# Splitting the first query and key weight chunk into a front and a rest, with a matching reorder of the opening loads, splits and projection matmuls

A Trainium2 kernel in raw Bass, reviewed for correctness before it was run.

## The reference

~~~python
import numpy as np
import jax
import jax.numpy as jnp
def _softmax(x, axis=-1):
    return jax.nn.softmax(x, axis=axis)
def _gelu(x):
    return jax.nn.gelu(x, approximate=True)
def _silu(x):
    return jax.nn.silu(x)
def _sigmoid(x):
    return jax.nn.sigmoid(x)
def _layernorm(x, axis=-1, eps=1e-05):
    m = jnp.mean(x, axis=axis, keepdims=True)
    v = jnp.var(x, axis=axis, keepdims=True)
    return (x - m) / jnp.sqrt(v + eps)
def _scatter_add(tgt, idx, src, axis=0):
    return tgt.at[idx].add(src)
def _segment_sum(src, seg, n):
    return jax.ops.segment_sum(src, seg, n)
kernel_name = 'mk_cond_resid_d1_seqx_r2_6301cc'
def setup_inputs(seed: int=0):
    np.random.seed(seed)
    _w = jnp.asarray
    def _rec_inputs():
        import jax
        import jax.numpy as jnp
        _rk = jax.random.key(seed)
        x = -0.0002928 + 1 * jax.random.normal(jax.random.fold_in(_rk, 1), (8, 512, 512), jnp.float32)
        _lenS = 512 - jax.random.randint(jax.random.fold_in(_rk, 7), (8,), 0, max(1, 512 // 4) + 1, jnp.int32)
        _lenS2 = 512 - jax.random.randint(jax.random.fold_in(_rk, 8), (8,), 0, max(1, 512 // 4) + 1, jnp.int32)
        cond_1024 = 0.0061147 + 1.02565 * jax.random.normal(jax.random.fold_in(_rk, 11), (8, 512), jnp.float32)
        return (x, cond_1024)
    x, cond_1024 = _rec_inputs()
    def _L0_cond_setup():
        import jax, jax.numpy as jnp
        import numpy as np
        D_MODEL = 512
        NUM_HEADS = 16
        HEAD_DIM = D_MODEL // NUM_HEADS
        def _split_heads(t):
            B, S, _ = t.shape
            return t.reshape(B, S, NUM_HEADS, HEAD_DIM).transpose(0, 2, 1, 3)
        key = jax.random.key(seed)
        ks = jax.random.split(key, 8)
        B, S = (4, 512)
        scale = 1.0 / np.sqrt(D_MODEL)
        return {'x': jax.random.normal(ks[0], (B, S, D_MODEL), jnp.float32), 'tokens': jax.random.normal(ks[1], (B, 1, D_MODEL), jnp.float32), 'Wq': jax.random.normal(ks[2], (D_MODEL, D_MODEL), jnp.float32) * scale, 'bq': jnp.zeros((D_MODEL,), jnp.float32), 'Wk': jax.random.normal(ks[3], (D_MODEL, D_MODEL), jnp.float32) * scale, 'bk': jnp.zeros((D_MODEL,), jnp.float32), 'Wv': jax.random.normal(ks[4], (D_MODEL, D_MODEL), jnp.float32) * scale, 'bv': jnp.zeros((D_MODEL,), jnp.float32)}
    _L0_cond_all = _L0_cond_setup()
    _L0_cond_in = {k: v for k, v in _L0_cond_all.items() if k in ('Wq', 'bq', 'Wk', 'bk', 'Wv', 'bv')}
    del _L0_cond_all
    return {'x': x, 'cond_1024': cond_1024, 'L0_cond_Wq': _L0_cond_in['Wq'], 'L0_cond_bq': _L0_cond_in['bq'], 'L0_cond_Wk': _L0_cond_in['Wk'], 'L0_cond_bk': _L0_cond_in['bk'], 'L0_cond_Wv': _L0_cond_in['Wv'], 'L0_cond_bv': _L0_cond_in['bv']}
def reference(x, cond_1024, L0_cond_Wq, L0_cond_bq, L0_cond_Wk, L0_cond_bk, L0_cond_Wv, L0_cond_bv):
    import jax
    import jax.numpy as jnp
    def _L0_cond_ref(x, tokens, Wq, bq, Wk, bk, Wv, bv):
        import jax, jax.numpy as jnp
        import numpy as np
        D_MODEL = 512
        NUM_HEADS = 16
        HEAD_DIM = D_MODEL // NUM_HEADS
        def _split_heads(t):
            B, S, _ = t.shape
            return t.reshape(B, S, NUM_HEADS, HEAD_DIM).transpose(0, 2, 1, 3)
        Q = _split_heads(x @ Wq.T + bq)
        K = _split_heads(x @ Wk.T + bk)
        V = _split_heads(x @ Wv.T + bv)
        tQ = _split_heads(tokens @ Wq.T + bq)
        tK = _split_heads(tokens @ Wk.T + bk)
        cQ = Q + tQ
        cK = K + tK
        scores = jnp.einsum('bhqd,bhkd->bhqk', cQ, cK) / jnp.sqrt(jnp.float32(HEAD_DIM))
        attn = jax.nn.softmax(scores, axis=-1)
        out = jnp.einsum('bhqk,bhkd->bhqd', attn, V)
        B, H, S, hd = out.shape
        return out.transpose(0, 2, 1, 3).reshape(B, S, D_MODEL)
    x = x + _L0_cond_ref(x, cond_1024[:, None, :], L0_cond_Wq, L0_cond_bq, L0_cond_Wk, L0_cond_bk, L0_cond_Wv, L0_cond_bv)
    return x
_drawn_inputs = setup_inputs
def setup_inputs(seed=0):
    import zlib
    import numpy as np
    out = dict(_drawn_inputs(seed))
    spreads = {'L0_cond_bq': (0.0, 0.38), 'L0_cond_bk': (0.0, 0.8), 'L0_cond_bv': (0.0, 0.1)}
    factors = {}
    for name, (base, spread) in spreads.items():
        noise = np.random.default_rng([zlib.crc32(name.encode()), seed]).standard_normal(out[name].shape)
        drawn = base * np.exp(spread * noise) if base else spread * noise
        out[name] = jnp.asarray(drawn.astype(out[name].dtype))
    for name, factor in factors.items():
        out[name] = (out[name] * factor).astype(out[name].dtype)
    return out
~~~

## The kernel before

This version passed the check below.

Parts that the change does not touch are left out, as marked.

~~~python
from contextlib import ExitStack
import concourse.bass as bass
from concourse import mybir
F32 = mybir.dt.float32
F32R = mybir.dt.float32r
ALU = mybir.AluOpType
ACT = mybir.ActivationFunctionType
AXX = mybir.AxisListType.X
P = 128
B, S, D = 8, 512, 512
H, HD = 16, 32
KC = D // P
G = B * KC
NSLOT = 3
NB = 2
SLOTS = 16
SCALE = float(HD) ** -0.5
FIN = 4
HALF = S // 2
WARM, V_AHEAD, Q_LO_BEHIND, OPENING = 4, 8, 22, 25
FIRST_ORDER = ((0, 0, 6), (1, 0, 3), (0, 6, 12), (1, 3, 12))
FIRST_MAXIMA = (0, 1, 1, 1, 2, 1, 1, 1, 1, 1, 1, 1, 1, 1, 1, 1)
MAX_LEAD = 9
FIRST_PROJ = (1, 2, 3, 3, 3, 3, 3, 2, 2, 2, 2, 2, 2, 2, 2, 2)
PROJ = (1, 1, 2, 2, 3, 3, 3, 3, 3, 3, 3, 2, 2, 2, 2, 1)
VALUES_AT, TOTALS_BEHIND = 1, 1
TURN_AT = 8
V_AT, X_COND_AT, X_AT, Q_HI_AT, K_HI_AT = 6, 2, 4, 10, 16
Q_LO_AT, K_LO_AT = 11, 17
FINISH_AT = (1, 1, 1, 1)
SUMS_AT = (4, 6)
BIAS_AT = 3
EARLY = 7
MAXIMA = ((1, 1, 1, 2, 1, 0, 2, 0, 1, 1, 1, 1, 2, 1, 0, 2),
          (1, 1, 2, 1, 1, 1, 0, 2, 0, 2, 0, 2, 1, 1, 1, 1),
          (1, 2, 2, 2, 0, 2, 0, 2, 0, 1, 1, 2, 1, 1, 1, 1),
          (1, 1, 1, 1, 2, 0, 0, 1, 0, 2, 1, 1, 0, 2, 1, 1),
          (1, 0, 1, 1, 1, 1, 1, 1, 0, 1, 1, 0, 1, 0, 0, 1),
          (1, 1, 0, 1, 1, 1, 0, 1, 1, 1, 0, 0, 0, 0, 0, 0))
LATE = (("q", 28), ("k", 28), ("q", 29), ("k", 29), ("q", 30), ("k", 30), ("q", 31), ("k", 31),
        ("v", 28), ("v", 29), ("v", 30), ("v", 31))
LATE_PROJ = ((1, 0, 3, 4, 4, 3, 3, 3, 0, 4, 1, 2, 3, 1, 2, 4),
             (0, 0, 4, 0, 4, 4, 1, 5, 1, 3, 1, 3, 2, 1, 1, 1),
             (2, 1, 5, 2, 4, 3, 2, 4, 4, 0, 3, 3, 1, 2, 1, 1),
             (1, 0, 1, 2, 4, 1, 5, 3, 1, 3, 2, 1, 2, 3, 1, 1),
             (1, 2, 1, 2, 0, 0, 0, 0, 0, 0, 0, 0, 0, 0, 0, 0))
LATE_HI = ((4, 10), (15, 22), (31, 34), (39, 43))
LATE_LO = ((5, 13), (16, 24), (32, 34), (40, 47))
LATE_V = (50, 57, 67, 69)
END_VALUES_AT = ((5, 13), (15,), (3, 7))
END_TURN_AT = 5
END_SUMS_AT = 11
POOL_ADDS = 2
END_BANKS = ((1, 7, 3), (2, 12, 4))
LAST_EARLY = (0, 1)
LAST_ORDER = (0, 2, 3)
def cond_attention(nc, xT, condT, wqT, wkT, wvT, biasT, outT):
    with ExitStack() as ctx:
        def sb(name, shape, dt=F32):
            return ctx.enter_context(nc.sbuf_tensor(name, shape, dt))
        def sem(name):
            return ctx.enter_context(nc.semaphore(name))
# ... lines 63 to 65 left out
        A = sb("A", [P, 4, S])
        room = nc.sbuf_base
        sb("weights", [P, 6, KC, D])
        after = room + 4 * 4 * KC * D
        Wh = nc.alloc_sbuf_tensor_at("Wh", [P, 2, KC, D], F32R, offset=room)
        Wl = nc.alloc_sbuf_tensor_at("Wl", [P, 2, KC, D], F32R, offset=room + 4 * 2 * KC * D)
        Wvh = nc.alloc_sbuf_tensor_at("Wvh", [P, KC, D], F32R, offset=after)
        Wvl = nc.alloc_sbuf_tensor_at("Wvl", [P, KC, D], F32R, offset=after + 4 * KC * D)
        Pt2 = nc.alloc_sbuf_tensor_at("Pt2", [P, KC, 4, S], F32, offset=room)
        A2 = nc.alloc_sbuf_tensor_at("A2", [P, 4, S], F32, offset=after)
        ends = nc.alloc_sbuf_tensor_at("ends", [P, 4, S], F32, offset=after + 4 * KC * D)
        Xh = sb("Xh", [P, 2, KC, S], F32R)
        Xl = sb("Xl", [P, 2, KC, S], F32R)
        V = sb("V", [P, 2, KC, D])
        xr = sb("xr", [P, 2, S])
        hi = sb("hi", [P, 2, S], F32R)
        lo = sb("lo", [P, 2, S], F32R)
        res = sb("res", [P, S])
        rr = sb("rr", [P, S])
        ot = sb("ot", [P, S])
        rc = sb("rc", [P, 16])
        mf = sb("mf", [P, 2, 16])
        mx = sb("mx", [P, 2, 32], F32R)
        mt = sb("mt", [P, 2, 32])
        ones = sb("ones", [P, HD])
        cond = sb("cond", [P, KC, B])
        cT = sb("cT", [P, KC, 32])
        sel = sb("sel", [P, 32])
        part_sums = sb("part_sums", [P, 2, 4, 16])
        bqk = sb("bqk", [P, 3, KC])
        b2 = sb("b2", [P, 2, KC])
        vb = sb("vb", [P, KC, B])
        bank = [ctx.enter_context(nc.psum_tensor(f"bank{i}", [P, 512], F32)) for i in range(8)]
        MXB = bank[0:2]
        STB = bank[2:4]
        OB = bank[4:6]
        RB = bank[6:8]
        d_c = sem("d_c")
        d_b = sem("d_b")
        d_w = [[sem(f"d_w{i}{kc}") for kc in range(KC)] for i in range(3)]
        d_x0 = [sem(f"d_x0{kc}") for kc in range(KC)]
        d_x = [sem(f"d_x{i}") for i in range(2)]
        d_st = [[sem(f"d_st{i}{qk}") for qk in range(2)] for i in range(NSLOT + 1)]
        d_mr = [sem(f"d_mr{i}") for i in range(2)]
        d_ks = sem("d_ks")
        d_res = sem("d_res")
        d_res_last = sem("d_res_last")
        d_out = sem("d_out")
        p_sel = sem("p_sel")
        p_ks = sem("p_ks")
        p_cT = sem("p_cT")
        p_w = sem("p_w")
        p_x = sem("p_x")
        p_mh = sem("p_mh")
        p_ml = sem("p_ml")
        p_a = sem("p_a")
        a_tc = sem("a_tc")
        a_w = sem("a_w")
        a_wv = sem("a_wv")
        a_x = sem("a_x")
        a_xc = sem("a_xc")
        a_hi = sem("a_hi")
        a_v = sem("a_v")
        a_e = sem("a_e")
        v_c = sem("v_c")
        v_z = sem("v_z")
        v_b2 = sem("v_b2")
        v_vb = sem("v_vb")
        v_w = sem("v_w")
        v_x = sem("v_x")
        v_lo = sem("v_lo")
        v_mx = sem("v_mx")
        v_mt = sem("v_mt")
        v_s = sem("v_s")
        v_f = sem("v_f")
        v_a = sem("v_a")
        v_mh = sem("v_mh")
        v_ml = sem("v_ml")
        a_rb = sem("a_rb")
        v_h = sem("v_h")
        p_h = sem("p_h")
        t_tc = sem("t_tc")
        t_vb = sem("t_vb")
        t_pj = sem("t_pj")
        t_vj = sem("t_vj")
        t_mx = sem("t_mx")
        t_st = sem("t_st")
        t_pv = sem("t_pv")
        t_l = sem("t_l")
        wdram = [wqT, wkT, wvT]
        wraw = [Pt[:, 0, :, :], Pt[:, 1, :, :], V[:, 1, :, :]]
        xraw = Pt[:, 3, :, :]
        turns = {}
        AHEAD = {("q", 1): STB[0], ("k", 1): STB[1]}
        def ring_bank(use):
            return AHEAD[use] if use in AHEAD else RB[turns[use] % NB]
        def freed(use):
            kind, g = use
            return {"q": (v_lo, 2 * g + 1), "k": (v_lo, 2 * g + 2), "v": (a_v, g + 1)}[kind]
        def v_bank():
            return ring_bank(("v", G - 1))
        def other_bank():
            return ring_bank(("v", G - 2))
        st_bank_of, st_bank_before, last_use = [], [], [-4, -3, -2, -1]
        for u in range(SLOTS * G):
            n = 2
            for i, slot, banks in END_BANKS:
                if u >= SLOTS * (G - 4 + i) + slot:
                    n = banks
# ... lines 175 to 188 left out
        def parts_before(g):
            return {0: None, 1: None, 2: 0}.get(g, g - 1)
        def stack_home(g):
            if g < G - 4:
# ... lines 193 to 211 left out
        def out_rows(g):
            return ends[:, g - (G - 4), :] if g >= G - 4 else ot[:, :]
        def st_unit(g, kc, j):
            return SLOTS * g + 4 * kc + j + 1
        def finished(g, i):
            return FIN * g + i
        def due(t, n, at, ahead, first=0):
            g = t - at // SLOTS + ahead
            return g if n == at % SLOTS and first <= g < G else None
        def projected(t, n, at, late_at):
            for g in (t + 3, t + 2):
                if 3 <= g < G - 4 and SLOTS * (g - 3) + at == SLOTS * t + n:
                    return g
            for g, slot in enumerate(late_at, G - 4):
                if SLOTS * (G - EARLY) + slot == SLOTS * t + n:
                    return g
            return None
        def tensor_program(e):
            order = []
            def take(use):
                if use in AHEAD:
                    return ring_bank(use)
                turns[use] = len(order)
                order.append(use)
                if len(order) > NB:
                    e.wait_ge(*freed(order[-1 - NB]))
                return ring_bank(use)
            def x_wait(b, kc):
                if b == 0:
                    e.wait_ge(v_x, kc + 1)
                else:
                    e.wait_ge(p_x, KC * (b - 1) + kc + 1)
            def project_qk(qk, g, n):
                b, c = divmod(g, KC)
                kc, i = divmod(n, 3)
                use = ("qk"[qk], g)
                if n == 0:
                    take(use)
                if g == 0 and kc > 1:
                    i = (0, 2, 1)[i]
                if b == 0 and kc == 0:
                    weights_wait(qk, c, i)
                if g == 0 and qk == 0 and i < 2:
                    e.wait_ge((a_x, v_x)[i], kc + 1)
                if b >= 1 and c == 0 and qk == 0 and i == 0:
                    x_wait(b, kc)
                w, x = ((Wh, Xh), (Wh, Xl), (Wl, Xh))[i]
                m = e.matmul(ring_bank(use)[:, :], w[:, qk, c, kc * P:(kc + 1) * P], x[:, b % 2, kc, :],
                             start=(n == 0), stop=(n == 11))
                if n == 11:
                    m.then_inc(t_pj, 1)
            def weights_wait(qk, c, i):
                if i == 0:
                    e.wait_ge(a_w, 2 * c + qk + 1)
                elif i == 2 and c < 2:
                    e.wait_ge(v_w, 2 * c + qk + 1)
                elif i == 2:
                    e.wait_ge(p_w, KC + 2 * (c - 2) + qk + 1)
            def warm_up():
                e.wait_ge(v_c, 1)
                for i in range(WARM):
                    e.matmul(MXB[0][:, 0:256], res[:, 0:P], res[:, 0:256], start=True, stop=True)
            def condition():
                e.wait_ge(p_cT, 1)
                for kc in range(KC):
                    e.wait_ge(d_w[2][kc], 16)
                for kc in range(KC):
                    m = e.matmul(OB[1][32 * kc:32 * kc + 32, :], cT[:, kc, :], wraw[2][:, kc, :], start=True, stop=True)
                m.then_inc(t_tc, 1)
            def condition_sum(bk):
                e.wait_ge(p_sel, 5)
                e.wait_ge(a_tc, 1)
                for c in range(KC):
                    for j in range(4):
                        m = e.matmul(bk[32 * j:32 * j + 32, 32 + c * B:32 + (c + 1) * B],
                                     rr[:, c * P + 32 * j:c * P + 32 * j + 32], sel[:, 0:B], start=True, stop=True)
                m.then_inc(t_vb, 1)
            def project_v(g, n):
                b, c = divmod(g, KC)
# ... lines 291 to 303 left out
            def project(kind, g, n):
                if kind == "v":
                    project_v(g, n)
                else:
                    project_qk("qk".index(kind), g, n)
            def maxima(u, total=None):
                g, m = divmod(u, SLOTS)
                qc, j = divmod(m, 4)
                q, k = stacked(0, g), stacked(1, g)
                if u >= 2:
                    e.wait_ge(v_mx, u - 1)
                if total is not None:
                    e.wait_ge(v_f, finished(total, 1))
                if m == 0:
# ... lines 318 to 389 left out
            warm_up()
            for qk, n0, n1 in FIRST_ORDER:
                for n in range(n0, n1):
                    project_qk(qk, 0, n)
# ... lines 394 to 406 left out
            for k, g, n in first[done:]:
                project(k, g, n)
            u, held = OPENING, None
            for t in range(G):
                i = t - (G - 3)
# ... lines 412 to 417 left out
                for n in range(SLOTS):
# ... lines 419 to 426 left out
                    for m in range(maxima_at(t, n)):
                        if m > 0:
                            for k, g, p in todo[:1]:
                                project(k, g, p)
                            todo = todo[1:]
                        maxima(u, held)
                        u, held = u + 1, None
                    for k, g, p in todo:
                        project(k, g, p)
                    if i < 0 and n == VALUES_AT and t >= 1:
                        values(t - 1, range(TOTALS_BEHIND))
                        if t >= 2:
                            e.wait_ge(v_mx, u - 1)
                            totals(t - 2, MXB[u % 2])
                            held = t - 2
                        values(t - 1, range(TOTALS_BEHIND, KC))
                        if t == 1:
                            condition_sum(OB[1])
                    elif i < 0:
                        pass
                    elif i == 0 and n == END_VALUES_AT[i][0]:
                        values(t - 1, (0, 1, 2, 3) if len(END_VALUES_AT[i]) == 1 else (0, 1))
                    elif n == END_VALUES_AT[i][0]:
                        values(t - 1, (0,))
                        end_totals(t - 3)
                        values(t - 1, (1, 2, 3) if len(END_VALUES_AT[i]) == 1 else (1,))
                    elif n in END_VALUES_AT[i] and t < G - 1:
                        values(t - 1, (2, 3))
                    elif n in END_VALUES_AT[i]:
                        values(t - 1, (2,))
                        end_totals(G - 3)
                        values(t - 1, (3,))
                    if t == G - 1 and n == END_SUMS_AT:
                        values(G - 1, LAST_EARLY)
                        last_sums(G - 2, (0,) + tuple(range(POOL_ADDS + 1, KC)))
            last_sums(G - 1, LAST_ORDER)
            values(G - 1, tuple(range(len(LAST_EARLY), KC)))
        def scalar_program(e):
            def w_hi(qk, c):
                e.wait_ge(d_w[qk][c], 16)
                e.activation(Wh[:, qk, c, :], wraw[qk][:, c, :], ACT.Copy).then_inc(a_w, 1)
            def wv_hi(kc):
                e.wait_ge(d_w[2][kc], 16)
                e.activation(Wvh[:, kc, :], wraw[2][:, kc, :], ACT.Copy).then_inc(a_wv, 1)
            def x0_hi(kc):
                e.wait_ge(d_x0[kc], 16)
                e.activation(Xh[:, 0, kc, :], xraw[:, kc, :], ACT.Identity, bias=cond[:, kc, 0:1]).then_inc(a_x, 1)
            def x_cond(b, kc):
                n = KC * (b - 1) + kc
                x = xr[:, n % 2, :]
                e.wait_ge(d_x[n % 2], 16 * (n // 2 + 1))
                e.activation(x, x, ACT.Identity, bias=cond[:, kc, b:b + 1]).then_inc(a_xc, 1)
            def x_hi(b, kc):
                n = KC * (b - 1) + kc
                e.wait_ge(a_xc, n + 1)
                if b >= 2 and kc == 0:
                    e.wait_ge(t_pj, 2 * KC * (b - 1))
                    e.wait_ge(t_vj, KC * (b - 1))
                e.activation(Xh[:, b % 2, kc, :], xr[:, n % 2, :], ACT.Copy).then_inc(a_x, 1)
            def copy_part():
                e.wait_ge(t_tc, 1)
                e.activation(rr[:, :], OB[1][:, :], ACT.Copy).then_inc(a_tc, 1)
            def qk_hi(qk, g):
                b, c = divmod(g, KC)
                e.wait_ge(t_pj, 2 * g + qk + 1)
                if qk == 0 and g == 0:
                    e.wait_ge(v_b2, 1)
                if (before := parts_before(g)) is not None:
                    stack_landed(e, qk, before)
                e.activation(hi_part(qk, g), ring_bank(("qk"[qk], g))[:, :], ACT.Identity,
                             bias=b2[:, qk, c:c + 1]).then_inc(a_hi, 1)
            def v_copy(g):
                b, c = divmod(g, KC)
                e.wait_ge(t_vj, g + 1)
                if b >= 2 and c == 0:
                    e.wait_ge(t_pv, KC * KC * (b - 1))
                e.activation(V[:, b % 2, c, :], ring_bank(("v", g))[:, :], ACT.Copy).then_inc(a_v, 1)
            def exps(g, n):
                kc, j = divmod(n, 4)
                u = SLOTS * g + n
                if n == 0 and g == G - 3:
                    e.wait_ge(t_pj, 2 * G)
                elif j == 0 and g >= 1 and g != G - 3:
                    before = g - 1 if g < G - 3 else g - 2
                    e.wait_ge(t_pv, KC * before + kc + 1)
                    e.wait_ge(p_a, 3 * before + max(kc, 1))
                if g == 0 and j == 3 and kc < 2:
                    e.wait_ge(p_w, KC + 3 + kc)
                e.wait_ge(t_st, u + 1)
                e.activation(exponentials(g)[:, kc, j, :], st_bank(u)[:, :], ACT.Exp, scale=SCALE).then_inc(a_e, 1)
            e.dma_start(cond[:, :, :], condT).then_inc(d_c, 16)
            e.wait_ge(v_c, 1)
            e.activation(rc[:, :], res[:, 0:16], ACT.Copy)
            e.wait_ge(d_c, 16)
            x0_hi(0)
            w_hi(0, 0)
            x0_hi(1)
            w_hi(1, 0)
            x0_hi(2)
            x0_hi(3)
            w_hi(0, 1)
            qk_hi(0, 0)
            w_hi(1, 1)
            wv_hi(0)
            qk_hi(1, 0)
            for kc in range(1, KC):
                wv_hi(kc)
            qk_hi(0, 1)
            qk_hi(1, 1)
            copy_part()
            w_hi(0, 2)
            w_hi(1, 2)
            v_copy(0)
            for kc in (0, 1):
                x_cond(1, kc)
                x_hi(1, kc)
            v_copy(1)
            w_hi(0, 3)
            w_hi(1, 3)
            v_copy(2)
            x_cond(1, 2)
            x_hi(1, 2)
            qk_hi(0, 2)
            e.wait_ge(v_mt, 1)
            rows = stacked(0, 0)[96:98, :, :].rearrange("h j (q a i) -> h (j q) a i", a=4, i=32)
            for a in (2, 3):
                e.dma_start(rows[:, :, a, :].bitcast(F32), mt[32 * a:32 * a + 32, 0, :]).then_inc(d_mr[0], 16)
            qk_hi(1, 2)
            for t in range(G):
                for n in range(SLOTS):
                    exps(t, n)
                    if (g := projected(t, n, V_AT, LATE_V)) is not None:
                        v_copy(g)
                    if (g := due(t, n, X_COND_AT, 3, 3)) is not None and g + KC < G:
                        x_cond(g // KC + 1, g % KC)
                    if (g := due(t, n, X_AT, 3, 3)) is not None and g + KC < G:
                        x_hi(g // KC + 1, g % KC)
                    if (g := projected(t, n, Q_HI_AT, [at[0] for at in LATE_HI])) is not None:
                        qk_hi(0, g)
                    if (g := projected(t, n, K_HI_AT, [at[1] for at in LATE_HI])) is not None:
                        qk_hi(1, g)
            g = G - 1
            b, c = divmod(g, KC)
            half = res_rows(g)[:, 0:HALF]
            e.wait_ge(d_res_last, 64)
            e.activation(half, half, ACT.Identity, bias=vb[:, c, b:b + 1]).then_inc(a_rb, 1)
            e.wait_ge(p_h, 1)
            e.dma_start(outT[b, c * P:(c + 1) * P, 0:HALF], out_rows(g)[:, 0:HALF]).then_inc(d_out, 16)
        def vector_program(e):
            def w_lo(qk, c):
                e.wait_ge(a_w, 2 * c + qk + 1)
                e.tensor_tensor(Wl[:, qk, c, :], wraw[qk][:, c, :], Wh[:, qk, c, :].bitcast(F32),
                                ALU.subtract).then_inc(v_w, 1)
            def x0_lo(kc):
                e.wait_ge(a_x, kc + 1)
                e.scalar_tensor_tensor(Xl[:, 0, kc, :], xraw[:, kc, :], cond[:, kc, 0:1], Xh[:, 0, kc, :].bitcast(F32),
                                       ALU.add, ALU.subtract).then_inc(v_x, 1)
            def no_maxima(sl):
                e.memset(Qs[96:128, sl, :, :].bitcast(F32), 0.0).then_inc(v_z, 1)
            def value_bias(bk):
                e.wait_ge(t_vb, 1)
                e.tensor_tensor(vb[:, :, :], bqk[:, 2, :].unsqueeze(2).to_broadcast([P, KC, B]),
                                bk[:, 32:32 + KC * B].rearrange("p (c b) -> p c b", b=B), ALU.subtract).then_inc(v_vb, 1)
            def qk_lo(qk, g):
                b, c = divmod(g, KC)
                if qk == 0 and g == 0:
                    e.wait_ge(v_b2, 1)
                e.wait_ge(a_hi, 2 * g + qk + 1)
                if (before := parts_before(g)) is not None:
                    stack_landed(e, qk, before)
                e.scalar_tensor_tensor(lo_part(qk, g), ring_bank(("qk"[qk], g))[:, :], b2[:, qk, c:c + 1],
                                       hi_part(qk, g).bitcast(F32), ALU.add, ALU.subtract).then_inc(v_lo, 1)
            def row_maxima(u):
                g, m = divmod(u, SLOTS)
                qc, j = divmod(m, 4)
                if m == 0 and g >= 2:
                    e.wait_ge(p_ml, g - 1)
                if m == 0 and g == G - 1:
                    e.wait_ge(a_v, G - 1)
                to = other_bank() if g == G - 1 else mf[:, g % 2, :]
                e.wait_ge(t_mx, u + 1)
                e.reduce_max(to[:, 4 * j + qc:4 * j + qc + 1], MXB[u % 2][:, :], AXX).then_inc(v_mx, 1)
            def last_parts():
                e.wait_ge(v_mx, SLOTS * G)
                e.wait_ge(v_mt, G - 2)
                m, g = other_bank()[:, 0:16], G - 1
                e.tensor_copy(mx[:, g % 2, 0:16], m).then_inc(v_mh, 1)
                e.wait_ge(v_mh, 1)
                e.tensor_tensor(mx[:, g % 2, 16:32], m, mx[:, g % 2, 0:16].bitcast(F32),
                                ALU.subtract).then_inc(v_ml, 1)
            def maxima_turned(g):
                if g < G - 1:
# ... lines 619 to 650 left out
                            rc[:, :].unsqueeze(2).to_broadcast([P, 16, 32])).then_inc(v_f, 1)
            def normalised(g):
                O = o_bank(g)
                e.wait_ge(v_f, finished(g, 2))
                e.wait_ge(t_pv, KC * (g + 1))
                e.tensor_tensor(O[:, :], O[:, :], rr[:, :], ALU.mult).then_inc(v_f, 1)
            def added(g):
                O = o_bank(g)
                b, c = divmod(g, KC)
                e.wait_ge(v_f, finished(g, 3))
                if g == 0:
                    e.wait_ge(v_vb, 1)
                if g < G - 4:
                    e.wait_ge(d_res, 16 * (g + 1))
                else:
                    e.wait_ge(d_res_last, 64)
                if 1 <= g < G - 4:
                    e.wait_ge(d_out, 16 * g)
                e.scalar_tensor_tensor(out_rows(g), O[:, :], vb[:, c, b:b + 1], res_rows(g),
                                       ALU.add, ALU.add).then_inc(v_f, 1)
            def last_finished():
                g = G - 1
                O, out = o_bank(g), out_rows(g)
                b, c = divmod(g, KC)
                e.wait_ge(v_f, finished(g, 2))
                e.wait_ge(t_pv, KC * (g + 1))
                e.tensor_tensor(out[:, 0:HALF], O[:, 0:HALF], rr[:, 0:HALF], ALU.mult).then_inc(v_h, 1)
                e.tensor_tensor(O[:, HALF:S], O[:, HALF:S], rr[:, HALF:S], ALU.mult).then_inc(v_f, 1)
                e.wait_ge(v_f, finished(g, 3))
                e.wait_ge(d_res_last, 64)
                e.scalar_tensor_tensor(out[:, HALF:S], O[:, HALF:S], vb[:, c, b:b + 1], res_rows(g)[:, HALF:S],
                                       ALU.add, ALU.add).then_inc(v_f, 1)
            e.memset(res[:, 0:256], 0.0).then_inc(v_c, 1)
            e.memset(cT[:, :, :], 0.0).then_inc(v_c, 1)
            e.memset(ones[:, :], 1.0).then_inc(v_c, 1)
            no_maxima(0)
            e.wait_ge(d_c, 16)
            x0_lo(0)
            w_lo(0, 0)
            x0_lo(1)
            w_lo(1, 0)
            x0_lo(2)
            x0_lo(3)
            e.wait_ge(d_b, 16)
            e.tensor_tensor(b2[:, :, :], bqk[:, 0:2, :], bqk[:, 0:2, :], ALU.add).then_inc(v_b2, 1)
            w_lo(0, 1)
            qk_lo(0, 0)
            w_lo(1, 1)
            qk_lo(1, 0)
            no_maxima(1)
            qk_lo(0, 1)
            no_maxima(2)
            qk_lo(1, 1)
            for u in range(OPENING):
                row_maxima(u)
                if u == SLOTS + 3:
                    maxima_turned(0)
                if u == Q_LO_BEHIND:
                    qk_lo(0, 2)
            qk_lo(1, 2)
            u = OPENING
            for t in range(G - 1):
                for n in range(SLOTS):
                    if (t, n) == (1, BIAS_AT):
                        value_bias(OB[1])
                    for _ in range(maxima_at(t, n)):
                        row_maxima(u)
                        u += 1
                    if t < G - 2 and (g := due(t, n, TURN_AT if t < G - 3 else END_TURN_AT, 1, 1)) is not None:
                        maxima_turned(g)
                    if (g := projected(t, n, Q_LO_AT, [at[0] for at in LATE_LO])) is not None:
                        qk_lo(0, g)
                    if t < G - 3 and (g := due(t, n, FINISH_AT[0], -2)) is not None:
                        sums_inverted(g, MXB[u % 2])
                    if t < G - 3 and (g := due(t, n, FINISH_AT[1], -2)) is not None:
                        inverse_turned(g)
                    if t < G - 3 and (g := due(t, n, FINISH_AT[2], -2)) is not None:
                        normalised(g)
                    if t < G - 3 and (g := due(t, n, FINISH_AT[3], -2)) is not None:
                        added(g)
                    if (g := projected(t, n, K_LO_AT, [at[1] for at in LATE_LO])) is not None:
                        qk_lo(1, g)
                    if t < G - 3 and (g := due(t, n, SUMS_AT[0], -1)) is not None:
                        key_sums(g, 0)
                    if t < G - 3 and (g := due(t, n, SUMS_AT[1], -1)) is not None:
                        key_sums(g, 1)
            def finish(g):
# ... lines 738 to 758 left out
        def pool_program(e):
            def w_lo(c):
                for qk in (0, 1):
                    e.wait_ge(a_w, 2 * c + qk + 1)
                    e.tensor_tensor(Wl[:, qk, c, :], wraw[qk][:, c, :], Wh[:, qk, c, :].bitcast(F32),
                                    ALU.subtract).then_inc(p_w, 1)
            def x_lo(b, kc):
                n = KC * (b - 1) + kc
                e.wait_ge(a_x, KC + n + 1)
                e.tensor_tensor(Xl[:, b % 2, kc, :], xr[:, n % 2, :], Xh[:, b % 2, kc, :].bitcast(F32),
                                ALU.subtract).then_inc(p_x, 1)
            def parts(g):
                e.wait_ge(v_mx, SLOTS * (g + 1))
# ... lines 772 to 775 left out
                e.tensor_tensor(mx[:, g % 2, 16:32], mf[:, g % 2, :], mx[:, g % 2, 0:16].bitcast(F32),
                                ALU.subtract).then_inc(p_ml, 1)
            def add(g, kc):
                if kc == 1 and g == 0:
# ... lines 780 to 801 left out
                e.memset(Ks[96:128, sl, :, :].bitcast(F32), -1.0).then_inc(p_ks, 1)
            e.wait_ge(p_ks, NSLOT)
            e.wait_ge(d_c, 16)
            e.wait_ge(v_c, 2)
            e.tensor_copy(cT[:, :, 0:B], cond[:, :, :]).then_inc(p_cT, 1)
            for kc in range(KC):
                e.wait_ge(a_wv, kc + 1)
                e.tensor_tensor(Wvl[:, kc, :], wraw[2][:, kc, :], Wvh[:, kc, :].bitcast(F32),
                                ALU.subtract).then_inc(p_w, 1)
            w_lo(2)
            x_lo(1, 0)
            x_lo(1, 1)
            parts(0)
            w_lo(3)
            x_lo(1, 2)
            for t in range(G - 3):
                if t >= 1:
                    add(t - 1, 3)
                b, kc = divmod(t + 3, KC)
                if b + 1 < B:
                    x_lo(b + 1, kc)
                parts(t + 1)
                add(t, 1)
                add(t, 2)
            parts(G - 2)
            add(G - 4, 3)
            add(G - 3, 1)
            add(G - 3, 2)
            add(G - 3, 3)
            for kc in range(1, POOL_ADDS + 1):
                add(G - 2, kc)
            half = out_rows(G - 1)[:, 0:HALF]
            e.wait_ge(a_rb, 1)
            e.wait_ge(v_h, 1)
            e.tensor_tensor(half, half, res_rows(G - 1)[:, 0:HALF], ALU.add).then_inc(p_h, 1)
        def sync_program(e):
            def w(i, n):
                e.dma_start(wraw[i][:, n, :], wdram[i][n]).then_inc(d_w[i][n], 16)
            def load_x0(kc):
                e.dma_start(xraw[:, kc, :], xT[0, kc * P:(kc + 1) * P, :]).then_inc(d_x0[kc], 16)
            def stack(qk, g):
                sl, _ = stack_home(g)
                dst = stacked(qk, g)
                if g >= NSLOT and g != G - 4 and qk == 0:
                    e.wait_ge(t_st, SLOTS * (stack_before(g) + 1))
                if g >= NSLOT and g != G - 4 and qk == 0:
                    e.dma_start(dst[96:98, :, :].bitcast(F32),
                                dst[98:100, :, :].bitcast(F32)).then_inc(d_st[sl][qk], 16)
                e.wait_ge(a_hi, 2 * g + qk + 1)
                for r in ((0, 1), (0, 2))[qk]:
                    e.dma_start(dst[r:96:3, :, :].bitcast(F32),
                                hi_part(qk, g).bitcast(F32)).then_inc(d_st[sl][qk], 16)
                e.wait_ge(v_lo, 2 * g + qk + 1)
                r = (2, 1)[qk]
                e.dma_start(dst[r:96:3, :, :].bitcast(F32),
                            lo_part(qk, g).bitcast(F32)).then_inc(d_st[sl][qk], 16)
            def maxima_rows(g):
                if g >= NSLOT and g != G - 4:
                    e.wait_ge(t_st, SLOTS * (stack_before(g) + 1))
                e.wait_ge(v_mt, g + 1)
                rows = stacked(0, g)[96:98, :, :].rearrange("h j (q a i) -> h (j q) a i", a=4, i=32)
                for a in range(4 if g > 0 else 2):
                    e.dma_start(rows[:, :, a, :].bitcast(F32),
                                mt[32 * a:32 * a + 32, g % 2, :]).then_inc(d_mr[g % 2], 16)
            def load_x(b, kc):
                n = KC * (b - 1) + kc
                if n >= 2:
                    e.wait_ge(p_x, n - 1)
                e.dma_start(xr[:, n % 2, :], xT[b, kc * P:(kc + 1) * P, :]).then_inc(d_x[n % 2], 16)
            def load_res(g):
                b, c = divmod(g, KC)
                if g >= G - 4:
                    for qk in (0, 1):
                        stack_landed(e, qk, G - 1)
                elif g >= 1:
                    e.wait_ge(v_f, finished(g - 1, FIN))
                e.dma_start(res_rows(g), xT[b, c * P:(c + 1) * P, :]).then_inc(d_res if g < G - 4 else d_res_last, 16)
            def store(g):
                b, c = divmod(g, KC)
                e.wait_ge(v_f, finished(g, FIN))
                e.dma_start(outT[b, c * P:(c + 1) * P, :], out_rows(g)).then_inc(d_out, 16)
            load_x0(0)
            w(0, 0)
            load_x0(1)
            w(1, 0)
            load_x0(2)
            load_x0(3)
            e.dma_start(bqk[:, :, :], biasT).then_inc(d_b, 16)
            w(0, 1)
            w(1, 1)
            for n in range(KC):
                w(2, n)
            stack(0, 0)
            stack(1, 0)
            w(0, 2)
            w(1, 2)
            load_x(1, 0)
            load_x(1, 1)
            stack(0, 1)
            stack(1, 1)
            w(0, 3)
            w(1, 3)
            load_x(1, 2)
            load_x(1, 3)
            maxima_rows(0)
            stack(0, 2)
            stack(1, 2)
            for t in range(G - 3):
                b, kc = divmod(t + 3, KC)
                if b + 1 < B and t >= 1:
                    load_x(b + 1, kc)
                if t >= 2:
                    load_res(t - 2)
                if 1 <= t <= G - EARLY:
                    stack(0, t + 2)
                    stack(1, t + 2)
                if t >= 2:
                    store(t - 2)
                if t == G - EARLY:
                    e.wait_ge(t_pj, 2 * (G - KC))
                    e.wait_ge(t_vj, G - KC)
                    e.dma_start(Xl[96:128, 0, :, :].bitcast(F32), Ks[96:128, 0, :, :].bitcast(F32)).then_inc(d_ks, 16)
                    e.dma_start(Xh[98:128, 0, :, :].bitcast(F32), Qs[98:128, 0, :, :].bitcast(F32)).then_inc(d_ks, 16)
                    e.dma_start(Xh[96:98, 0, :, :].bitcast(F32), Qs[98:100, 0, :, :].bitcast(F32)).then_inc(d_ks, 16)
                if t >= G - EARLY:
# ... lines 927 to 960 left out
def kernel(x, cond_1024, L0_cond_Wq, L0_cond_bq, L0_cond_Wk, L0_cond_bk, L0_cond_Wv, L0_cond_bv):
# ... lines 962 to 981 left out
    args = [nc.dram_tensor(n, a.shape, mybir.dt.from_np(a.dtype), kind="ExternalInput").ap()
            for n, a in arrays.items()]
    out = nc.dram_tensor("outT", (B, D, S), F32, kind="ExternalOutput").ap()
# ... lines 985 to 988 left out
~~~

## The change

The first projection group is meant to start sooner. The Q and K weight chunk for group 0 is loaded and split into its hi and lo parts in two pieces: the first 256 columns, which feed contraction chunks 0 and 1, and then the other 256. New semaphores `d_wf`, `a_wf` and `v_wf` carry the front piece. The opening matmuls alternate Q and K one contraction chunk at a time, so that TensorE consumes pieces in roughly the order in which they arrive.

~~~diff
--- before.py
+++ after.py
@@ -17,9 +17,10 @@
 SCALE = float(HD) ** -0.5
 FIN = 4
 HALF = S // 2
 WARM, V_AHEAD, Q_LO_BEHIND, OPENING = 4, 8, 22, 25
-FIRST_ORDER = ((0, 0, 6), (1, 0, 3), (0, 6, 12), (1, 3, 12))
+FIRST_ORDER = ((0, 0, 3), (1, 0, 3), (0, 3, 6), (1, 3, 6), (0, 6, 9), (1, 6, 9), (0, 9, 12), (1, 9, 12))
+FRONT = 2 * P
 FIRST_MAXIMA = (0, 1, 1, 1, 2, 1, 1, 1, 1, 1, 1, 1, 1, 1, 1, 1)
 MAX_LEAD = 9
 FIRST_PROJ = (1, 2, 3, 3, 3, 3, 3, 2, 2, 2, 2, 2, 2, 2, 2, 2)
 PROJ = (1, 1, 2, 2, 3, 3, 3, 3, 3, 3, 3, 2, 2, 2, 2, 1)
@@ -102,8 +103,9 @@
         RB = bank[6:8]
         d_c = sem("d_c")
         d_b = sem("d_b")
         d_w = [[sem(f"d_w{i}{kc}") for kc in range(KC)] for i in range(3)]
+        d_wf = [sem(f"d_wf{i}") for i in range(2)]
         d_x0 = [sem(f"d_x0{kc}") for kc in range(KC)]
         d_x = [sem(f"d_x{i}") for i in range(2)]
         d_st = [[sem(f"d_st{i}{qk}") for qk in range(2)] for i in range(NSLOT + 1)]
         d_mr = [sem(f"d_mr{i}") for i in range(2)]
@@ -121,8 +123,9 @@
         p_a = sem("p_a")
         a_tc = sem("a_tc")
         a_w = sem("a_w")
         a_wv = sem("a_wv")
+        a_wf = sem("a_wf")
         a_x = sem("a_x")
         a_xc = sem("a_xc")
         a_hi = sem("a_hi")
         a_v = sem("a_v")
@@ -132,8 +135,9 @@
         v_b2 = sem("v_b2")
         v_vb = sem("v_vb")
         v_w = sem("v_w")
         v_x = sem("v_x")
+        v_wf = sem("v_wf")
         v_lo = sem("v_lo")
         v_mx = sem("v_mx")
         v_mt = sem("v_mt")
         v_s = sem("v_s")
@@ -246,11 +250,13 @@
                 kc, i = divmod(n, 3)
                 use = ("qk"[qk], g)
                 if n == 0:
                     take(use)
-                if g == 0 and kc > 1:
+                if g == 0 and kc > 0:
                     i = (0, 2, 1)[i]
-                if b == 0 and kc == 0:
+                if g == 0 and kc == 0 and i != 1:
+                    e.wait_ge((a_wf, None, v_wf)[i], qk + 1)
+                if (g == 0 and kc == 2) or (b == 0 and c > 0 and kc == 0):
                     weights_wait(qk, c, i)
                 if g == 0 and qk == 0 and i < 2:
                     e.wait_ge((a_x, v_x)[i], kc + 1)
                 if b >= 1 and c == 0 and qk == 0 and i == 0:
@@ -461,11 +467,15 @@
                         last_sums(G - 2, (0,) + tuple(range(POOL_ADDS + 1, KC)))
             last_sums(G - 1, LAST_ORDER)
             values(G - 1, tuple(range(len(LAST_EARLY), KC)))
         def scalar_program(e):
+            def front_hi(qk):
+                e.wait_ge(d_wf[qk], 16)
+                e.activation(Wh[:, qk, 0, 0:FRONT], wraw[qk][:, 0, 0:FRONT], ACT.Copy).then_inc(a_wf, 1)
             def w_hi(qk, c):
+                n = FRONT if c == 0 else 0
                 e.wait_ge(d_w[qk][c], 16)
-                e.activation(Wh[:, qk, c, :], wraw[qk][:, c, :], ACT.Copy).then_inc(a_w, 1)
+                e.activation(Wh[:, qk, c, n:D], wraw[qk][:, c, n:D], ACT.Copy).then_inc(a_w, 1)
             def wv_hi(kc):
                 e.wait_ge(d_w[2][kc], 16)
                 e.activation(Wvh[:, kc, :], wraw[2][:, kc, :], ACT.Copy).then_inc(a_wv, 1)
             def x0_hi(kc):
@@ -518,12 +528,14 @@
             e.wait_ge(v_c, 1)
             e.activation(rc[:, :], res[:, 0:16], ACT.Copy)
             e.wait_ge(d_c, 16)
             x0_hi(0)
+            front_hi(0)
+            front_hi(1)
+            x0_hi(1)
+            x0_hi(2)
             w_hi(0, 0)
-            x0_hi(1)
             w_hi(1, 0)
-            x0_hi(2)
             x0_hi(3)
             w_hi(0, 1)
             qk_hi(0, 0)
             w_hi(1, 1)
@@ -572,11 +584,16 @@
             e.activation(half, half, ACT.Identity, bias=vb[:, c, b:b + 1]).then_inc(a_rb, 1)
             e.wait_ge(p_h, 1)
             e.dma_start(outT[b, c * P:(c + 1) * P, 0:HALF], out_rows(g)[:, 0:HALF]).then_inc(d_out, 16)
         def vector_program(e):
+            def front_lo(qk):
+                e.wait_ge(a_wf, qk + 1)
+                e.tensor_tensor(Wl[:, qk, 0, 0:FRONT], wraw[qk][:, 0, 0:FRONT], Wh[:, qk, 0, 0:FRONT].bitcast(F32),
+                                ALU.subtract).then_inc(v_wf, 1)
             def w_lo(qk, c):
+                n = FRONT if c == 0 else 0
                 e.wait_ge(a_w, 2 * c + qk + 1)
-                e.tensor_tensor(Wl[:, qk, c, :], wraw[qk][:, c, :], Wh[:, qk, c, :].bitcast(F32),
+                e.tensor_tensor(Wl[:, qk, c, n:D], wraw[qk][:, c, n:D], Wh[:, qk, c, n:D].bitcast(F32),
                                 ALU.subtract).then_inc(v_w, 1)
             def x0_lo(kc):
                 e.wait_ge(a_x, kc + 1)
                 e.scalar_tensor_tensor(Xl[:, 0, kc, :], xraw[:, kc, :], cond[:, kc, 0:1], Xh[:, 0, kc, :].bitcast(F32),
@@ -685,12 +702,14 @@
             e.memset(ones[:, :], 1.0).then_inc(v_c, 1)
             no_maxima(0)
             e.wait_ge(d_c, 16)
             x0_lo(0)
+            front_lo(0)
+            front_lo(1)
+            x0_lo(1)
+            x0_lo(2)
             w_lo(0, 0)
-            x0_lo(1)
             w_lo(1, 0)
-            x0_lo(2)
             x0_lo(3)
             e.wait_ge(d_b, 16)
             e.tensor_tensor(b2[:, :, :], bqk[:, 0:2, :], bqk[:, 0:2, :], ALU.add).then_inc(v_b2, 1)
             w_lo(0, 1)
@@ -836,8 +855,12 @@
             e.tensor_tensor(half, half, res_rows(G - 1)[:, 0:HALF], ALU.add).then_inc(p_h, 1)
         def sync_program(e):
             def w(i, n):
                 e.dma_start(wraw[i][:, n, :], wdram[i][n]).then_inc(d_w[i][n], 16)
+            def front(i):
+                e.dma_start(wraw[i][:, 0, 0:FRONT], wdram[i][0][:, 0:FRONT]).then_inc(d_wf[i], 16)
+            def rest(i):
+                e.dma_start(wraw[i][:, 0, FRONT:D], wdram[i][0][:, FRONT:D]).then_inc(d_w[i][0], 16)
             def load_x0(kc):
                 e.dma_start(xraw[:, kc, :], xT[0, kc * P:(kc + 1) * P, :]).then_inc(d_x0[kc], 16)
             def stack(qk, g):
                 sl, _ = stack_home(g)
@@ -880,12 +903,14 @@
                 b, c = divmod(g, KC)
                 e.wait_ge(v_f, finished(g, FIN))
                 e.dma_start(outT[b, c * P:(c + 1) * P, :], out_rows(g)).then_inc(d_out, 16)
             load_x0(0)
-            w(0, 0)
+            front(0)
+            front(1)
             load_x0(1)
-            w(1, 0)
             load_x0(2)
+            rest(0)
+            rest(1)
             load_x0(3)
             e.dma_start(bqk[:, :, :], biasT).then_inc(d_b, 16)
             w(0, 1)
             w(1, 1)
~~~

## The check

The check is the build for the chip, then a run in the instruction-level simulator with its race detector on. The run must end, and the outputs must be finite and agree with the reference within bounds. The ways it can end:

A. it passes
B. a data race: two accesses to the same memory (SBUF, PSUM or DRAM) that nothing orders, a PSUM bank conflict among them
C. a semaphore race: a wait that different increments can meet, or an increment or clear that is not ordered with a wait and can change what the wait sees
D. deadlock or hang: instructions wait on each other for ever, whether the build finds the cycle, the simulator stops, or the run times out
E. NaN or inf turns up in an output or on the way
F. wrong values: finite, but they differ from the reference by more than the check allows
G. a read of memory that was never written or still holds another tile's data, or an access out of bounds
H. the build refuses the kernel: no space, an operand or instruction that the hardware rules do not allow, or a check of the builder such as low-precision accumulation
I. the chip stops the program with an error

## The review, before the run

**Column split against use.** The matmul reads `w[:, qk, c, kc * P:(kc + 1) * P]`. With `FRONT = 2 * P`, kc 0 and 1 lie in columns 0:256, and kc 2 and 3 in 256:512. `front_hi`/`front_lo` and `w_hi`/`w_lo` with `n = FRONT if c == 0` tile 0:512 with no gap and no overlap. For c > 0, `n` is 0 and the old full-width operation remains.

**Waits on TensorE, group 0.**
- At kc 0, i=0 waits `a_wf >= qk+1` and i=2 waits `v_wf >= qk+1`. i=1 reuses Wh, already waited for, and the `None` entry is never used because of `i != 1`.
- At kc 1, the same front pieces are already covered by program order.
- At kc 2, `weights_wait(qk, 0, i)` asks `a_w >= qk+1` at i=0 and `v_w >= qk+1` at i=2. The order is now 0, 2, 1, so each wait precedes its first use.
- At kc 3, kc 2 covers it.
- Groups 1 to 3 keep their waits through `b == 0 and c > 0 and kc == 0`.

**X waits.** Of the Q and K projections of group 0, only Q waits on `a_x` and `v_x`, so K needs Q to go first at kc 0, 1 and 3. The new `FIRST_ORDER` gives Q n0..n1 before K n0..n1 in all four pairs. This is safe.

**Counts.**
- `a_wf` and `v_wf` reach 1 for Q and 2 for K, each from a single engine in order.
- `a_w` still runs 1, 2 for c=0 and 3, 4 for c=1. `v_w` ends at 4 as before.
- `d_w[0][0]` and `d_w[1][0]` get one 16 from `rest`. Each `d_wf[i]` gets one 16 from `front`.
- No semaphore has two DMAs in flight. Four more semaphores bring the visible total to about 79.

**Deadlock.**
- Scalar runs x0_hi(0), front 0, front 1, x0_hi(1), x0_hi(2), w_hi(0,0), w_hi(1,0), x0_hi(3), w_hi(0,1), then `qk_hi(0, 0)`, which waits `t_pj >= 1`.
- Q's n=11 needs `a_x` 4, `v_x` 4, `a_w` 2 and `v_w` 2, because K's kc 2 stands before it. All of these come from scalar and vector work before either engine waits on a projection.
- Vector follows the same order as scalar, so each of its waits refers to an earlier scalar operation.
- Sync issues every one of its loads involved before its first wait, in `stack(0, 0)`.
- Q's n=11 still comes before K's, so the meaning of `t_pj` 1 and 2 is kept.

**PSUM.** Q0 takes `RB[0]` and K0 takes `RB[1]`. Neither has to wait in `take`, since two uses do not exceed NB=2. The groups interleave more finely but sit in different banks, so neither `start` disturbs the other; the Trainium skill's PSUM page confines the clearing to one bank. The earlier version also interleaved them.

**Reuse of raw memory.** `wraw` aliases Pt, and `exps(0, 0)` and `exps(0, 4)` overwrite the c=0 weights. Vector's reads in `front_lo` are ordered by `v_wf` to TensorE, then `t_st` to scalar. Its reads in `w_lo` go through `v_w`, still waited for before group 0 finishes. The loading DMAs are ordered by scalar's own `d_wf` and `d_w` waits. The xraw path through `v_x` is unchanged. The later overlay of Wh/Wl by Pt2 stays behind `t_pj >= 2 * G`.

**Concurrent access inside one tensor.** Scalar may write Wh 256:512 while vector and TensorE read 0:256. The byte ranges are disjoint and contiguous in each partition.

**Shapes and dtypes.** `wdram[i][0][:, 0:FRONT]` is [128, 256] against an equal destination, given that `wdram[i][n]` already matches a [128, 512] slice. The host packing is not shown. Outputs stay F32R.

**Numerics.** Only the addition order at kc 1 changes (lo-weight before lo-x), which is a rounding-level difference.

Least trusted is the moved weight wait, `(g == 0 and kc == 2)`. It holds because FRONT is exactly two chunks and the permutation puts i=0 first; both are true here.

Chances: A 93%, B 2%, C 1%, D 1%, E 0.5%, F 1%, G 0.5%, H 0.9%, I 0.1%.

Forecast: A.

## The result

The version passed the check. It also gave the right result on a Trainium2 chip.

## Which parts matter

Each of these was run through the same check:

- the change without its part at lines 465 to 525 (from `def w_hi(qk, c):`) of the kernel before: deadlocked ("DeadlockException: Deadlock detected! / simulate(): machine quiescent with 26 timeline(s) still parked — deadlock: /   core 0 I-4537: parked on SemWait { wait: SyncWait { sync_type: semaphore, id: 173, ant_name: Some("t_pj"), wait_mode: sem_ge_imm, wait_value: Some(1), wait_reg: None }, receive_overhead_ns: 4 }")
- the change without its part at lines 840 to 888 (from `def load_x0(kc):`) of the kernel before: deadlocked ("DeadlockException: Deadlock detected! / simulate(): machine quiescent with 34 timeline(s) still parked — deadlock: /   core 0 I-4525: parked on SemWait { wait: SyncWait { sync_type: semaphore, id: 114, ant_name: Some("d_wf0"), wait_mode: sem_ge_imm, wait_value: Some(16), wait_reg: None }, receive_overhead_ns: 8 }")

## Why

**The split is exact.** The projection reads `w[:, qk, c, kc * P:(kc + 1) * P]`. With `FRONT = 2 * P`, chunks kc 0 and 1 lie in columns 0:256 and kc 2 and 3 in 256:512. The DMAs (`front`, `rest`) and both splits (`front_hi`/`w_hi`, `front_lo`/`w_lo` with `n = FRONT if c == 0 else 0`) cut at the same column. For c > 0 they stay full width.

**TensorE waits for each half before its first use.**
- At kc 0 the line `e.wait_ge((a_wf, None, v_wf)[i], qk + 1)` covers i=0 (Wh) and i=2 (Wl). Chunk kc 1 reads the same front pieces later on the same engine.
- At kc 2 `(g == 0 and kc == 2)` calls `weights_wait`, which asks `a_w` and `v_w` for `qk + 1`. Chunk kc 3 follows it.
- The permutation `(0, 2, 1)` starts with i=0, so the Wh wait precedes both uses of Wh.
- Of the Q and K projections of group 0, only Q waits on `a_x` and `v_x`. In each pair of `FIRST_ORDER` Q precedes K, so K inherits those waits.

**The counts agree.** `a_wf` and `v_wf` each reach 1 for Q and 2 for K, from one engine in order. `a_w` still gives 1 and 2 for chunk c=0, then 3 and 4 for c=1. Each `d_wf[i]` receives 16 once, and `d_w[0][0]` and `d_w[1][0]` receive 16 once from `rest`. Vector reads raw weights after `a_wf` or `a_w`, which scalar raises only after its own DMA wait.

**Nothing waits in a circle.** The order on scalar is x0_hi(0), front 0, front 1, x0_hi(1), x0_hi(2), both rests, x0_hi(3), w_hi(0, 1), then `qk_hi(0, 0)`, the first wait on `t_pj`. Q's n=11 needs `a_x` 4 and `v_x` 4, and K's kc 2 before it needs `a_w` 2 and `v_w` 2. All come from work ahead of that wait. Sync issues its loads involved before `stack(0, 0)`.

**PSUM.** Q0 takes `RB[0]` and K0 `RB[1]`, so the finer interleaving never has two open groups in one bank.

**What the runs with a part left out decide.**
- Without the scalar part, `front_hi` is gone, and it holds the only increment of `a_wf`. In code order, TensorE's first projection matmul waits for `a_wf`, and its `t_pj` increment comes later, at n=11. Scalar runs through w_hi(0, 1) and then reaches `qk_hi(0, 0)`, which waits for `t_pj` 1. Scalar waits for TensorE, which waits for an increment that no instruction makes. The printed line is the scalar end of that chain.
- Without the sync part, no DMA raises `d_wf`. Scalar stops at `front_hi(0)`, its second opening split, and the printed wait on `d_wf0` for 16 is that line. TensorE and vector, which need `a_wf`, then stop behind it.

So producer and consumer of the front piece must change together.

**Small slips that would break it (not run).** Dropping the kc 2 wait would let TensorE read columns 256:512 before they are split. Leaving `w_hi` full width beside `front_hi` would rewrite Wh 0:256 with nothing ordering that write against TensorE's reads. Putting K ahead of Q at kc 1 or kc 3 would remove K's X ordering there; at kc 2 the waits on `a_w` 2 and `v_w` 2 come after the X splits in engine order. Raising one shared semaphore for `front` and `rest` would let mixed completions meet a wait of 16; the Trainium skill's "DMA: Bandwidth & Descriptors" page describes that failure.

**Not settled.** No run removes a single wait, so the need for each one rests on reading. The `FIRST_ORDER` change was not tested alone. `exponentials` and the score matmuls are left out of the listing, so the ordering of the later reuse of Pt is only partly visible. No timing is shown, so whether the first group starts sooner is open.

## On a chip

The version also gave the right result on a Trainium2 chip, so the simulator pass is confirmed for that run, as the result states. One right result does not show that every ordering holds under other DMA timing; that rests on the semaphore waits in the code. Nothing shown gives a time.

## The review in hindsight

The forecast was right. The step that decided it was the deadlock trace: scalar's opening order up to `qk_hi(0, 0)` set against what Q's n=11 needs, "because K's kc 2 stands before it". Together with the column arithmetic and the counts of `a_wf`, `v_wf` and `a_w`, it closed the new paths. The two runs with a part left out stop on waits along this same chain.

Two statements were wider than the text supports. "No semaphore has two DMAs in flight" holds for the new and changed semaphores, but not for the kernel: `stack` issues two hi DMAs back to back on `d_st[sl][qk]`. The statement that `exps(0, 0)` and `exps(0, 4)` overwrite the c=0 weights depends on `exponentials`, which is left out, and the review did not mark it as inferred. The visible wait on `p_w` at `j == 3` supports that reading. Neither affects the outcome.

## What to carry to other kernels

When one load is split into a front and a rest, check that the DMA, each derived copy and the consumer's wait all cut at the same column, and that no wait for one piece can be met by the other piece's completion instead; here front and rest have separate semaphores. Then walk each engine's program up to its first wait on a result and list which increments that result needs. Both runs with one engine's part left out deadlocked on an increment that no longer existed, and in one the printed wait stood downstream of the missing increment, so follow the chain back to its source.
